# Relaxed pacing of the indirect gathers and scatters on the GpSimd queue, layers 0 to 3

A Trainium2 kernel in raw Bass, reviewed for correctness before it was run.

## The reference

~~~python
import numpy as np
import jax
import jax.numpy as jnp
def _softmax(x, axis=-1):
    return jax.nn.softmax(x, axis=axis)
def _gelu(x):
    return jax.nn.gelu(x, approximate=True)
def _silu(x):
    return jax.nn.silu(x)
def _sigmoid(x):
    return jax.nn.sigmoid(x)
def _layernorm(x, axis=-1, eps=1e-05):
    m = jnp.mean(x, axis=axis, keepdims=True)
    v = jnp.var(x, axis=axis, keepdims=True)
    return (x - m) / jnp.sqrt(v + eps)
def _scatter_add(tgt, idx, src, axis=0):
    return tgt.at[idx].add(src)
def _segment_sum(src, seg, n):
    return jax.ops.segment_sum(src, seg, n)
kernel_name = 'mk_gnn_resnorm_d4_gnn_r32_118aaa'
def setup_inputs(seed: int=0):
    np.random.seed(seed)
    _w = jnp.asarray
    def _rec_inputs():
        import jax
        import jax.numpy as jnp
        _gk = jax.random.key(seed)
        x = -0.0001006 + 1 * jax.random.normal(jax.random.fold_in(_gk, 1), (50000, 96), jnp.float32)
        src = jax.random.randint(jax.random.fold_in(_gk, 2), (50000,), 0, 50000, jnp.int32)
        dst = jax.random.randint(jax.random.fold_in(_gk, 3), (50000,), 0, 50000, jnp.int32)
        _o = jnp.argsort(dst, stable=True)
        src = src[_o]
        dst = dst[_o]
        edge_attr_32 = 0.000196303 + 1.00016 * jax.random.normal(jax.random.fold_in(_gk, 12), (50000, 32), jnp.float32)
        return (x, src, dst, edge_attr_32)
    x, src, dst, edge_attr_32 = _rec_inputs()
    def _L0_gnn_setup():
        import jax, jax.numpy as jnp
        import numpy as np
        N_NODES = 50000
        N_EDGES = 25000
        D_FEAT = 96
        OUT_DIM = 96
        key = jax.random.key(seed)
        k1, k2, k3, k4 = jax.random.split(key, 4)
        x = jax.random.normal(k1, (N_NODES, D_FEAT), dtype=jnp.float32)
        W = jax.random.normal(k2, (D_FEAT, OUT_DIM), dtype=jnp.float32) / np.sqrt(D_FEAT)
        b = jnp.zeros((OUT_DIM,), dtype=jnp.float32)
        src = jax.random.randint(k3, (N_EDGES,), 0, N_NODES, dtype=jnp.int64)
        dst = jax.random.randint(k4, (N_EDGES,), 0, N_NODES, dtype=jnp.int64)
        return {'x': x, 'W': W, 'b': b, 'src': src, 'dst': dst}
    _L0_gnn_all = _L0_gnn_setup()
    _L0_gnn_in = {k: v for k, v in _L0_gnn_all.items() if k in ('W', 'b')}
    del _L0_gnn_all
    def _L1_gnn_setup():
        import jax, jax.numpy as jnp
        import numpy as np
        N, E = (50000, 25000)
        DIN = DOUT = 96
        DE = 32
        def _egnn_conv(x, src, dst, edge_attr, W_msg, W_edge, W_root, b):
            msg = x[src] @ W_msg + edge_attr @ W_edge
            agg = jax.ops.segment_max(msg, dst, num_segments=x.shape[0])
            agg = jnp.where(jnp.isneginf(agg), 0.0, agg)
            return agg + x @ W_root + b
        key = jax.random.key(seed)
        ks = jax.random.split(key, 10)
        rn = lambda k, sh, sc: jax.random.normal(k, sh, jnp.float32) * sc
        return {'X': rn(ks[0], (N, DIN), 1.0), 'edge_index': jax.random.randint(ks[1], (2, E), 0, N, jnp.int32), 'edge_attr': rn(ks[2], (E, DE), 1.0), 'W1_msg': rn(ks[3], (DIN, DOUT), DIN ** (-0.5)), 'W1_edge': rn(ks[4], (DE, DOUT), DE ** (-0.5)), 'W1_root': rn(ks[5], (DIN, DOUT), DIN ** (-0.5)), 'b1': jnp.zeros((DOUT,), jnp.float32), 'W2_msg': rn(ks[6], (DOUT, DOUT), DOUT ** (-0.5)), 'W2_edge': rn(ks[7], (DE, DOUT), DE ** (-0.5)), 'W2_root': rn(ks[8], (DOUT, DOUT), DOUT ** (-0.5)), 'b2': jnp.zeros((DOUT,), jnp.float32)}
    _L1_gnn_all = _L1_gnn_setup()
    _L1_gnn_in = {k: v for k, v in _L1_gnn_all.items() if k in ('W1_msg', 'W1_edge', 'W1_root', 'b1', 'W2_msg', 'W2_edge', 'W2_root', 'b2')}
    del _L1_gnn_all
    def _L2_gnn_setup():
        import jax, jax.numpy as jnp
        import numpy as np
        EPS = 1e-07
        BETA = 1.0
        key = jax.random.key(seed)
        k1, k2, k3, k4 = jax.random.split(key, 4)
        N, E, D_IN, D_OUT = (50000, 25000, 96, 96)
        feat = jax.random.normal(k1, (N, D_IN), dtype=jnp.float32)
        src = jax.random.randint(k2, (E,), 0, N, dtype=jnp.int32)
        dst = jax.random.randint(k3, (E,), 0, N, dtype=jnp.int32)
        W = jax.random.normal(k4, (D_IN, D_OUT), dtype=jnp.float32) / np.sqrt(D_IN)
        b = jnp.zeros((D_OUT,), dtype=jnp.float32)
        return {'feat': feat, 'src': src, 'dst': dst, 'W': W, 'b': b}
    _L2_gnn_all = _L2_gnn_setup()
    _L2_gnn_in = {k: v for k, v in _L2_gnn_all.items() if k in ('W', 'b')}
    del _L2_gnn_all
    def _L3_gnn_setup():
        import jax, jax.numpy as jnp
        import numpy as np
        N_NODES = 50000
        N_EDGES = 25000
        D_IN = 96
        D_OUT = 96
        NEG_SLOPE = 0.2
        key = jax.random.key(seed)
        k1, k2, k3, k4, k5 = jax.random.split(key, 5)
        x = jax.random.normal(k1, (N_NODES, D_IN), dtype=jnp.float32)
        W = jax.random.normal(k2, (D_IN, D_OUT), dtype=jnp.float32) * (1.0 / np.sqrt(D_IN))
        att_src = jax.random.normal(k3, (D_OUT,), dtype=jnp.float32) * 0.1
        att_dst = jax.random.normal(k4, (D_OUT,), dtype=jnp.float32) * 0.1
        bias = jnp.zeros((D_OUT,), dtype=jnp.float32)
        edge_index = jax.random.randint(k5, (2, N_EDGES), 0, N_NODES, dtype=jnp.int64)
        return {'x': x, 'W': W, 'att_src': att_src, 'att_dst': att_dst, 'bias': bias, 'edge_index': edge_index}
    _L3_gnn_all = _L3_gnn_setup()
    _L3_gnn_in = {k: v for k, v in _L3_gnn_all.items() if k in ('W', 'att_src', 'att_dst', 'bias')}
    del _L3_gnn_all
    return {'x': x, 'src': src, 'dst': dst, 'edge_attr_32': edge_attr_32, 'L0_gnn_W': _L0_gnn_in['W'], 'L0_gnn_b': _L0_gnn_in['b'], 'L1_gnn_W1_msg': _L1_gnn_in['W1_msg'], 'L1_gnn_W1_edge': _L1_gnn_in['W1_edge'], 'L1_gnn_W1_root': _L1_gnn_in['W1_root'], 'L1_gnn_b1': _L1_gnn_in['b1'], 'L1_gnn_W2_msg': _L1_gnn_in['W2_msg'], 'L1_gnn_W2_edge': _L1_gnn_in['W2_edge'], 'L1_gnn_W2_root': _L1_gnn_in['W2_root'], 'L1_gnn_b2': _L1_gnn_in['b2'], 'L2_gnn_W': _L2_gnn_in['W'], 'L2_gnn_b': _L2_gnn_in['b'], 'L3_gnn_W': _L3_gnn_in['W'], 'L3_gnn_att_src': _L3_gnn_in['att_src'], 'L3_gnn_att_dst': _L3_gnn_in['att_dst'], 'L3_gnn_bias': _L3_gnn_in['bias']}
def reference(x, src, dst, edge_attr_32, L0_gnn_W, L0_gnn_b, L1_gnn_W1_msg, L1_gnn_W1_edge, L1_gnn_W1_root, L1_gnn_b1, L1_gnn_W2_msg, L1_gnn_W2_edge, L1_gnn_W2_root, L1_gnn_b2, L2_gnn_W, L2_gnn_b, L3_gnn_W, L3_gnn_att_src, L3_gnn_att_dst, L3_gnn_bias):
    import jax
    import jax.numpy as jnp
    def _L0_gnn_ref(x, W, b, src, dst):
        import jax, jax.numpy as jnp
        import numpy as np
        N_NODES = 50000
        N_EDGES = 25000
        D_FEAT = 96
        OUT_DIM = 96
        ones = jnp.ones(src.shape[0], dtype=x.dtype)
        deg_out = jax.ops.segment_sum(ones, src, num_segments=N_NODES)
        deg_in = jax.ops.segment_sum(ones, dst, num_segments=N_NODES)
        inv_sqrt_out = jnp.where(deg_out > 0, jax.lax.rsqrt(deg_out), 0.0)
        inv_sqrt_in = jnp.where(deg_in > 0, jax.lax.rsqrt(deg_in), 0.0)
        h = x @ W
        coef = inv_sqrt_out[src] * inv_sqrt_in[dst]
        msg = h[src] * coef[:, None]
        agg = jax.ops.segment_sum(msg, dst, num_segments=N_NODES)
        return agg + b
    def _L1_gnn_ref(X, edge_index, edge_attr, W1_msg, W1_edge, W1_root, b1, W2_msg, W2_edge, W2_root, b2):
        import jax, jax.numpy as jnp
        import numpy as np
        N, E = (50000, 25000)
        DIN = DOUT = 96
        DE = 32
        def _egnn_conv(x, src, dst, edge_attr, W_msg, W_edge, W_root, b):
            msg = x[src] @ W_msg + edge_attr @ W_edge
            agg = jax.ops.segment_max(msg, dst, num_segments=x.shape[0])
            agg = jnp.where(jnp.isneginf(agg), 0.0, agg)
            return agg + x @ W_root + b
        src, dst = (edge_index[0], edge_index[1])
        c1 = jax.nn.leaky_relu(_egnn_conv(X, src, dst, edge_attr, W1_msg, W1_edge, W1_root, b1))
        c2 = jax.nn.leaky_relu(_egnn_conv(c1, src, dst, edge_attr, W2_msg, W2_edge, W2_root, b2))
        return c2
    def _L2_gnn_ref(feat, src, dst, W, b):
        import jax, jax.numpy as jnp
        import numpy as np
        EPS = 1e-07
        BETA = 1.0
        N = feat.shape[0]
        m = jax.nn.relu(feat[src]) + EPS
        logits = BETA * m
        seg_max = jax.ops.segment_max(logits, dst, num_segments=N)
        ex = jnp.exp(logits - seg_max[dst])
        denom = jax.ops.segment_sum(ex, dst, num_segments=N)
        a = ex / denom[dst]
        msg = jax.ops.segment_sum(a * m, dst, num_segments=N)
        feats = feat + msg
        return feats @ W + b
    def _L3_gnn_ref(x, W, att_src, att_dst, bias, edge_index):
        import jax, jax.numpy as jnp
        import numpy as np
        N_NODES = 50000
        N_EDGES = 25000
        D_IN = 96
        D_OUT = 96
        NEG_SLOPE = 0.2
        N = x.shape[0]
        h = x @ W
        loops = jnp.arange(N, dtype=edge_index.dtype)
        src = jnp.concatenate([edge_index[0], loops])
        dst = jnp.concatenate([edge_index[1], loops])
        a_src = h @ att_src
        a_dst = h @ att_dst
        e = jax.nn.leaky_relu(a_src[src] + a_dst[dst], NEG_SLOPE)
        m = jax.ops.segment_max(e, dst, num_segments=N)
        e = jnp.exp(e - m[dst])
        denom = jax.ops.segment_sum(e, dst, num_segments=N)
        alpha = e / (denom[dst] + 1e-16)
        out = jax.ops.segment_sum(h[src] * alpha[:, None], dst, num_segments=N)
        return jnp.tanh(out + bias)
    edge_index = jnp.stack([src, dst])
    x = _layernorm(x + _L0_gnn_ref(x, L0_gnn_W, L0_gnn_b, src, dst), axis=-1)
    x = _layernorm(x + _L1_gnn_ref(x, edge_index, edge_attr_32, L1_gnn_W1_msg, L1_gnn_W1_edge, L1_gnn_W1_root, L1_gnn_b1, L1_gnn_W2_msg, L1_gnn_W2_edge, L1_gnn_W2_root, L1_gnn_b2), axis=-1)
    x = _layernorm(x + _L2_gnn_ref(x, src, dst, L2_gnn_W, L2_gnn_b), axis=-1)
    x = _layernorm(x + _L3_gnn_ref(x, L3_gnn_W, L3_gnn_att_src, L3_gnn_att_dst, L3_gnn_bias, edge_index), axis=-1)
    return x
_drawn_inputs = setup_inputs
def setup_inputs(seed=0):
    import zlib
    import numpy as np
    out = dict(_drawn_inputs(seed))
    spreads = {'L0_gnn_b': (0.0, 0.1),
     'L1_gnn_b1': (0.0, 0.1),
     'L1_gnn_b2': (0.0, 0.1),
     'L2_gnn_b': (0.0, 0.1),
     'L3_gnn_bias': (0.0, 0.1)}
    factors = {}
    for name, (base, spread) in spreads.items():
        noise = np.random.default_rng([zlib.crc32(name.encode()), seed]).standard_normal(out[name].shape)
        drawn = base * np.exp(spread * noise) if base else spread * noise
        out[name] = jnp.asarray(drawn.astype(out[name].dtype))
    for name, factor in factors.items():
        out[name] = (out[name] * factor).astype(out[name].dtype)
    return out
~~~

## The kernel before

This version passed the check below.

Parts that the change does not touch are left out, as marked.

~~~python
import numpy as np
import concourse.bass as bass
from concourse import mybir
from contextlib import ExitStack
F32 = mybir.dt.float32
I32 = mybir.dt.int32
F16 = mybir.dt.float16
ALU = mybir.AluOpType
ACT = mybir.ActivationFunctionType
D = 96
DE = 32
Q = 8
N_NODES = 50000
N_EDGES = 50000
RAW = 8
LATE = 43
K = 391
KP = K + K % 2
NP = 128 * K
EP = NP
NCH = (K + Q - 1) // Q
FIX = K
TR = EP + 128
YW = D + 2
COUNT, ROW = D, D + 1
BITS = 9
BIG = 1.0e38
FAR = 1 << 20
WHOLE = 1.5 * (1 << 23)
LN_EPS = 1e-5
MSG_EPS = 1e-7
LEAK = 0.01
LEAK_ATT = 0.2
LATE_COL = (NCH - 1) * Q
# ... lines 35 to 37 left out
class Stage(ExitStack):
# ... lines 39 to 41 left out
    def sem(self, name):
        self.sems.append(self.enter_context(self.nc.semaphore(name)))
# ... lines 44 to 53 left out
STARTS = [b * Q for b in range(NCH - 1)] + [NCH * Q - 8, NCH * Q - 4, NCH * Q - 2, K, K + 1]
NL = len(STARTS) - 2
# ... lines 56 to 70 left out
class Landed:
    def __init__(self, k, name, slots, first=0):
        self.first = first
        self.slots = [k.sem(f"{name}_gathered{s}") for s in range(slots)]
        self.late = [k.sem(f"{name}_late{c}") for c in range(NCH, NL)]
    def of(self, c):
        return self.slots[c % len(self.slots)] if c < NCH else self.late[c - NCH]
    def by(self, c):
        return 16 * ((c - self.first) // len(self.slots) * Q + width(c)) if c < NCH else 16 * width(c)
def entering(step):
# ... lines 81 to 87 left out
def select_head(dve, k, F, tile, w):
    dve.tensor_scalar(F[:, 0, 0:w], F[:, 0, 0:w], k.head_early[:, 0:1], None, ALU.mult)
    dve.drain()
    for c in range(NCH - 1, NL):
        for q in range(width(c)):
# ... lines 93 to 95 left out
            dve.drain()
def rounds(n, s, of):
    return (n - s + of - 1) // of
def clear(sp, sems):
    numbers = sorted(s.num for s in sems)
# ... lines 101 to 135 left out
def segment_kernel(nc, x, src_k, dst_ext, dst_before, starts, edge_k, W0, b0, W1m, W1e, W1r, b1, W2m, W2e, W2r, b2,
                   Wg, bg, Wa, att, ba, out):
    ctx = ExitStack()
    with ctx:
        def sb(name, shape, dt=F32):
            return ctx.enter_context(nc.sbuf_tensor(name, shape, dt))
        def sem(name):
            return ctx.enter_context(nc.semaphore(name))
        dram = lambda name, shape: nc.dram_tensor(name, shape, F32).ap()
# ... lines 145 to 194 left out
def numbering(nc, k, stage, src_k, dst_ext, x, xraw):
    EXACT = 3
    ctx = ExitStack()
    with ctx:
        def sb(name, shape, dt=F32):
            return ctx.enter_context(nc.sbuf_tensor("nu_" + name, shape, dt))
        def ps(name):
            return ctx.enter_context(nc.psum_tensor("nu_" + name, [128, 512], F32))
# ... lines 203 to 228 left out
        E = sb("E", [128, K])
        raw = sb("raw", [128, RAW, Q, D])
        psC, psU, psO = ps("psC"), ps("psU"), ps("psO")
        table = nc.dram_tensor("nu_table", (NP + K, 1), F32).ap()
# ... lines 233 to 410 left out
def entry(nc, k, stage, x, dst_before, starts, xs):
    RING = 8
    HOT = 4
    NHOT = (K + HOT - 1) // HOT
    YRING = 4
    HELD_BACK = 36
    TILES = RAW * Q
    GROUPS = TILES // HOT
    LOOKS = 3
    ctx = ExitStack()
    with ctx:
        def sb(name, shape, dt=F32):
            return ctx.enter_context(nc.sbuf_tensor("en_" + name, shape, dt))
        def ps(name, banks=1):
            return ctx.enter_context(nc.psum_tensor("en_" + name, [128, banks * 512], F32))
# ... lines 426 to 732 left out
def layer0(nc, k, stage, old, x, xraw, xs, hist, t1, r1, W0, b0, Wm, Wr, b):
    SLOTS = 4
    HALF = Q // 2
    ctx = ExitStack()
    with ctx:
        def sb(name, shape, dt=F32):
            return ctx.enter_context(nc.sbuf_tensor("l0_" + name, shape, dt))
        def ps(name, banks):
            return ctx.enter_context(nc.psum_tensor("l0_" + name, [128, banks * 512], F32))
# ... lines 742 to 747 left out
        G = sb("G", [128, SLOTS, Q, YW])
        F = sb("F", [128, 1, YW])
# ... lines 750 to 758 left out
        N = psN[:, :].rearrange("p (q d) -> p q d", q=Q)
        P = psP[:, :].rearrange("p (b d) -> p b d", b=4)
        sums = psN[:, 512:512 + ROW]
        weights = sem("weights")
        gathered = Landed(k, "l0", SLOTS, RAW)
        raw_in = [sem(f"raw_in{s}") for s in range(SLOTS)]
        placed = [k.sem(f"l0_placed{c}") for c in range(LATE, NCH + 1)]
# ... lines 766 to 773 left out
        copied_s = sem("copied_s")
        mixed = sem("mixed")
        joined = sem("joined")
        measured = sem("measured")
        rooted = sem("rooted")
        factored = sem("factored")
        normed = sem("normed")
        turned_x = sem("turned_x")
        copied_x = sem("copied_x")
        multiplied = sem("multiplied")
        taken = sem("taken")
        stored = [sem(f"stored{u}") for u in range(2)]
        tile = lambda c: place(G, c) if c < NL else F[:, :, :]
        parts = lambda c: [range(a, min(a + HALF, width(c))) for a in range(0, width(c), HALF)]
        LAST = NL + 2
        block = ctx.enter_context(nc.Block())
        @block.sync
        def _(sp):
            clear(sp, old.sems)
            sp.dma_start(w0[:, :], W0).then_inc(weights, 16)
            sp.dma_start(w[0:D, 0:D], Wm).then_inc(weights, 16)
            sp.dma_start(w[0:D, D:2 * D], Wr).then_inc(weights, 16)
            sp.dma_start(w[D:D + 1, D:2 * D], b).then_inc(weights, 16)
            sp.dma_start(b0r[:, :], b0.to_broadcast([128, D])).then_inc(weights, 16)
            raw_rows = xraw.rearrange("(p c q) d -> p c q d", p=128, q=Q)
            def load_raw(c):
                s = c % SLOTS
                if c >= SLOTS:
                    sp.wait_ge(turned_s, fours(c - SLOTS + 1))
                    sp.wait_ge(counted, c - SLOTS + 1)
                    sp.wait_ge(chained, c - SLOTS + 2)
                    sp.wait_ge(kept[s], 16 * (c // SLOTS))
                sp.dma_start(tile(c)[:, :, 0:D], raw_rows[:, c, :, :]).then_inc(raw_in[s], 16)
            for c in range(SLOTS):
                load_raw(c)
            for t in range(LAST + 1):
                if t >= 2 and t + 2 < RAW:
                    load_raw(t + 2)
                if t < NCH - 1:
                    sp.wait_ge(chained, t + 1)
                    sp.dma_start(sums_of(hist, t), tile(t)).then_inc(kept[t % SLOTS], 16)
                c = t - 2
                if c >= 0:
                    u, n = c % 2, width(c)
                    sp.wait_ge(taken, c + 1)
                    sp.dma_start(part_of(t1, c), tr_out[:, u, 0:n, 0:D]).then_inc(stored[u], 16)
                    sp.dma_start(part_of(r1, c), tr_out[:, u, 0:n, D:2 * D]).then_inc(stored[u], 16)
            for u in range(2):
                sp.wait_ge(stored[u], 32 * rounds(NL + 1, u, 2))
        @block.gpsimd
        def _(pool):
            for c in range(LATE, NCH + 1):
                for q in range(tiles(c)):
                    at = cols(c).start + q
                    pool.indirect_dma_start(k.O[:, at, :], None, x,
                                            bass.IndirectOffsetOnAxis(k.nidx[:, at:at + 1], 0))\
                        .then_inc(placed[c - LATE], 16)
            for c in range(RAW, NL):
                s = c % SLOTS
                if RAW < c < NCH:
                    pool.wait_ge(gathered.of(c - 1), gathered.by(c - 1))
                if SLOTS <= c < NCH:
                    pool.wait_ge(turned_s, fours(c - SLOTS + 1))
                    pool.wait_ge(counted, c - SLOTS + 1)
                    pool.wait_ge(chained, c - SLOTS + 2)
                    pool.wait_ge(kept[s], 16 * (c // SLOTS))
                for q in range(width(c)):
                    at = STARTS[c] + q
                    pool.indirect_dma_start(tile(c)[:, q, :], None, xs,
                                            bass.IndirectOffsetOnAxis(k.src[:, at:at + 1], 0))\
                        .then_inc(gathered.of(c), 16)
            for s in range(SLOTS):
                pool.wait_ge(kept[s], 16 * kept_before(s, SLOTS))
            pool.indirect_dma_start(F[:, 0, :], None, hist, bass.IndirectOffsetOnAxis(k.hrow[:, 0:1], 0))\
                .then_inc(headed, 16)
        @block.vector
        def _(dve):
            dve.memset(w[D:D + 1, 0:D], 0.0)
            dve.memset(xT[D:D + 1, :, :], 1.0).then_inc(ready, 1)
            dve.wait_ge(weights, 80)
            def chain(c):
                S = tile(c)
                if c < RAW:
                    dve.wait_ge(raw_in[c % SLOTS], 16 * (c // SLOTS + 1))
                    dve.memset(S[:, :, COUNT:YW], 1.0)
                    dve.tensor_tensor(S[:, :, 0:D], S[:, :, 0:D],
                                      k.raw_factor[:, span(c)].unsqueeze(2).to_broadcast([128, Q, D]), ALU.mult)
                else:
                    dve.wait_ge(gathered.of(c), gathered.by(c))
                    dve.tensor_copy(k.src[:, span(c)], S[:, :, ROW])
                dve.drain()
                for q in range(width(c)):
                    at = STARTS[c] + q
                    if at:
                        if q and at > 1:
                            dve.wait_ge(linked, links(c, q - 1))
                        before = S[:, q - 1, 0:ROW] if q else tile(c - 1)[:, width(c - 1) - 1, 0:ROW]
                        done = dve.scalar_tensor_tensor(S[:, q, 0:ROW], before, k.cont[:, at:at + 1],
                                                        S[:, q, 0:ROW], ALU.mult, ALU.add)
                        done.then_inc(linked if q < width(c) - 1 else chained, 1)
            def close():
                dve.wait_ge(headed, 16)
                select_head(dve, k, F, tile, ROW)
                dve.wait_ge(carried, 1)
                dve.tensor_tensor(F[:, 0, 0:ROW], F[:, 0, 0:ROW], sums, ALU.add).then_inc(chained, 1)
            def join(c):
                u, n, v = c % 2, width(c), inv[:, c % 4, 0:width(c)]
                block = STARTS[c] // Q if c < NL else NCH
                if c == NL or STARTS[c] % Q == 0:
                    if block < LATE:
                        early = k.early_placed
                        dve.wait_ge(early[block % len(early)], 128 * (block // len(early)) + 16 * tiles(block))
                    else:
                        dve.wait_ge(placed[block - LATE], 16 * tiles(block))
                    for q in range(0, tiles(block), 2):
                        a, n2 = cols(block).start + q, min(2, tiles(block) - q)
                        dve.tensor_tensor(k.O[:, a:a + n2, :], k.O[:, a:a + n2, :],
                                          b0r[:, :].unsqueeze(1).to_broadcast([128, n2, D]), ALU.add)
                dve.wait_ge(counted, c + 1)
                dve.reciprocal(v, v)
                dve.drain()
# ... lines 895 to 1019 left out
def layer1(nc, k, stage, old, name, table, root_rows, hist, edge_k, We, to, node):
    first = name == "a"
    SLOTS = 4
    HELD = 3
    ctx = ExitStack()
    with ctx:
        def sb(tag, shape, dt=F32):
            return ctx.enter_context(nc.sbuf_tensor(f"l1{name}_{tag}", shape, dt))
        def ps(tag, banks):
            return ctx.enter_context(nc.psum_tensor(f"l1{name}_{tag}", [128, banks * 512], F32))
# ... lines 1030 to 1032 left out
        G = sb("G", [128, SLOTS, Q, D])
        F = sb("F", [128, 1, D])
        R = sb("R", [128, HELD, Q, D])
# ... lines 1036 to 1038 left out
        if first:
# ... lines 1040 to 1044 left out
            P = psP[:, :].rearrange("p (q d) -> p q d", q=Q)
# ... lines 1046 to 1053 left out
        WAYS = 1 if first else 2
        psE = [ps(f"psE{u}", 2) for u in range(WAYS)]
        E = [half[:, :].rearrange("p (q d) -> p q d", q=Q) for half in psE]
        weights = sem("weights")
        ready = sem("ready")
        gathered = Landed(k, f"l1{name}", SLOTS)
        kept = [sem(f"kept{s}") for s in range(SLOTS)]
        edge_in = [sem(f"edge_in{u}") for u in range(2)]
# ... lines 1062 to 1072 left out
        stored = [sem(f"stored{u}") for u in range(2)]
        if first:
            turned, copied, multiplied = sem("turned"), sem("copied"), sem("multiplied")
            taken_t, taken_r = sem("taken_t"), sem("taken_r")
        else:
            measured, rooted, factored, normed = sem("measured"), sem("rooted"), sem("factored"), sem("normed")
            relued, exped, weighted = sem("relued"), sem("exped"), sem("weighted")
        tile = lambda c: place(G, c) if c < NL else F[:, :, :]
        V = lambda c: E[STARTS[c] // Q % WAYS][:, STARTS[c] % Q:STARTS[c] % Q + width(c), 0:D]
        LAST = NL + 1
        block = ctx.enter_context(nc.Block())
        @block.sync
        def _(sp):
            clear(sp, old.sems)
            sp.dma_start(we[:, :], We).then_inc(weights, 16)
            if first:
                Wm, Wr, b = node
                sp.dma_start(w[0:D, 0:D], Wm).then_inc(weights, 16)
                sp.dma_start(w[0:D, D:2 * D], Wr).then_inc(weights, 16)
                sp.dma_start(w[D:D + 1, D:2 * D], b).then_inc(weights, 16)
            def load(c):
                for h in range(2) if c < NCH else []:
                    if c >= 1:
                        sp.wait_ge(edged, 2 * (c - 1) + h + 1)
                    sp.dma_start(edge[:, h, :], edge_k[c][:, h * 512:(h + 1) * 512]).then_inc(edge_in[h], 16)
                if c >= HELD:
                    sp.wait_ge(turned if first else joined, c - HELD + 1)
                sp.dma_start(R[:, c % HELD, 0:width(c), :], part_of(root_rows, c)).then_inc(rows_in[c % HELD], 16)
            def store(c):
                u, n = c % 2, width(c)
                if first:
                    sp.wait_ge(taken_t, c + 1)
                    sp.dma_start(part_of(to[0], c), t_out[:, u, 0:n, :]).then_inc(stored[u], 16)
                    sp.wait_ge(taken_r, c + 1)
                    sp.dma_start(part_of(to[1], c), r_out[:, u, 0:n, :]).then_inc(stored[u], 16)
                else:
                    sp.wait_ge(weighted, c + 1)
                    sp.dma_start(part_of(to[0], c), t_out[:, u, 0:n, :]).then_inc(stored[u], 16)
            def keep(h):
                sp.wait_ge(chained, h + 1)
                sp.dma_start(sums_of(hist, h), tile(h)).then_inc(kept[STARTS[h] // Q % SLOTS], 16)
            load(0)
            for t in range(LAST + 1):
                if t < NCH:
                    load(t + 1)
                if t < NCH - 1:
                    keep(t)
                if t == NCH - 1:
                    load(NL - 1)
                if t == NCH:
                    load(NL)
                if t >= 1:
                    store(t - 1)
            for u in range(2):
                sp.wait_ge(stored[u], (32 if first else 16) * rounds(NL + 1, u, 2))
        @block.gpsimd
        def _(pool):
            for c in range(NL):
                s = c % SLOTS
                if 1 <= c < NCH:
                    pool.wait_ge(gathered.of(c - 1), gathered.by(c - 1))
                if SLOTS <= c < NCH:
                    pool.wait_ge(joined, c - SLOTS + 1)
                    pool.wait_ge(chained, c - SLOTS + 2)
                    pool.wait_ge(kept[s], 16 * (c // SLOTS))
                for q in range(width(c)):
                    at = STARTS[c] + q
                    pool.indirect_dma_start(tile(c)[:, q, :], None, table,
                                            bass.IndirectOffsetOnAxis(k.src[:, at:at + 1], 0))\
                        .then_inc(gathered.of(c), 16)
            for s in range(SLOTS):
                pool.wait_ge(kept[s], 16 * kept_before(s, SLOTS))
            pool.indirect_dma_start(F[:, 0, :], None, hist, bass.IndirectOffsetOnAxis(k.hrow[:, 0:1], 0))\
                .then_inc(headed, 16)
        @block.vector
        def _(dve):
            if first:
                dve.memset(w[D:D + 1, 0:D], 0.0)
                dve.memset(xT[D:D + 1, :], 1.0)
            dve.memset(chain_out[:, 0:1], 0.0).then_inc(ready, 1)
            def chain(c):
                S = tile(c)
                by = S if first else V(c)
                if first:
                    dve.wait_ge(gathered.of(c), gathered.by(c))
                dve.wait_ge(edged, fours(c + 1 if c < NCH else NL))
                if first:
                    dve.tensor_tensor(S, S, V(c), ALU.add).then_inc(added, 1)
                    dve.drain()
                else:
                    if c == 0:
                        dve.tensor_copy(S[:, 0, :], by[:, 0, :])
                    dve.drain()
                for q in range(width(c)):
                    at = STARTS[c] + q
                    if at:
                        if q and at > 1:
                            dve.wait_ge(linked, links(c, q - 1))
                        before = S[:, q - 1, :] if q else tile(c - 1)[:, width(c - 1) - 1, :]
                        done = dve.scalar_tensor_tensor(S[:, q, :], before, k.restart[:, at:at + 1], by[:, q, :],
                                                        ALU.add, ALU.max)
                        done.then_inc(linked if q < width(c) - 1 else chained, 1)
            def close():
                dve.wait_ge(headed, 16)
                select_head(dve, k, F, tile, D)
                dve.wait_ge(ends_turned, 1)
                dve.tensor_copy(chain_in[:, :], psE[0][0:D, 0:128])
                dve.drain()
                dve.tensor_tensor_scan(chain_out[:, 1:129], k.through[:, :], chain_in[:, :], 0.0, ALU.add, ALU.max)\
                   .then_inc(ends_chained, 1)
                dve.wait_ge(carried, 1)
                dve.scalar_tensor_tensor(F[:, 0, :], psE[0][:, 512:512 + D], k.no_carry[:, 0:1], F[:, 0, :],
                                         ALU.add, ALU.max)
                dve.drain()
            def join(c):
                n, s = width(c), c % HELD
                r = R[:, s, 0:n, :]
                dve.wait_ge(rows_in[s], 16 * (c // HELD + 1))
                dve.drain()
                if c < NL:
                    for q in range(n):
# ... lines 1194 to 1282 left out
        def _(pe):
            pe.wait_ge(weights, 64 if first else 16)
            pe.wait_ge(ready, 1)
            def edges(c):
# ... lines 1287 to 1289 left out
                else:
                    if WAYS <= c < NCH:
                        pe.wait_ge(chained, c - WAYS + 1)
                    pe.wait_ge(gathered.of(c), gathered.by(c))
                for a in range(0, width(c), 4):
                    n, at = min(4, width(c) - a), STARTS[c] % Q + a
# ... lines 1296 to 1331 left out
def layer2(nc, k, stage, old, table, hist, t4, Wg, bg, Wa, att, ba):
    SLOTS = 3
    W2 = 2 * D
    ctx = ExitStack()
    with ctx:
        def sb(name, shape, dt=F32):
            return ctx.enter_context(nc.sbuf_tensor("l2_" + name, shape, dt))
        def ps(name, banks):
            return ctx.enter_context(nc.psum_tensor("l2_" + name, [128, banks * 512], F32))
# ... lines 1341 to 1346 left out
        G = sb("G", [128, SLOTS, Q, W2])
        F = sb("F", [128, 1, W2])
# ... lines 1349 to 1359 left out
        N = psN[:, :].rearrange("p (q d) -> p q d", q=Q)
        W4 = D + 2
        PACK = 5
        P0 = psP[:, 0:PACK * W4].rearrange("p (q d) -> p q d", q=PACK)
        P1 = psP[:, 512:512 + (Q - PACK) * W4].rearrange("p (q d) -> p q d", q=Q - PACK)
        sums = psT[:, 512:512 + W2]
        def parts(n):
            return [(0, min(n, PACK), P0)] + ([(PACK, n, P1)] if n > PACK else [])
        weights = sem("weights")
        ready = sem("ready")
        set_up = sem("set_up")
        widened = sem("widened")
        gathered = Landed(k, "l2", SLOTS)
        kept = [sem(f"kept{s}") for s in range(SLOTS)]
        headed = k.sem("l2_headed")
        chained = sem("chained")
        linked = sem("linked")
        carried = sem("carried")
        copied = sem("copied")
        inverted = sem("inverted")
        joined = sem("joined")
        turned_v = sem("turned_v")
        copied_v = sem("copied_v")
        mixed = sem("mixed")
        added = sem("added")
        measured = sem("measured")
        rooted = sem("rooted")
        factored = sem("factored")
        normed = sem("normed")
        turned_x = sem("turned_x")
        copied_x = sem("copied_x")
        multiplied = sem("multiplied")
        taken = sem("taken")
        taken_own = sem("taken_own")
        stored = [sem(f"stored{u}") for u in range(2)]
        tile = lambda c: place(G, c) if c < NL else F[:, :, :]
        LATE = 0
        LAST = NL + LATE + 5
        block = ctx.enter_context(nc.Block())
        @block.sync
        def _(sp):
            clear(sp, old.sems)
            sp.dma_start(wg[0:D, :], Wg).then_inc(weights, 16)
            sp.dma_start(wg[D:D + 1, :], bg).then_inc(weights, 16)
            sp.dma_start(w4[0:D, 0:D], Wa).then_inc(weights, 16)
            sp.dma_start(att_in[:, :], att).then_inc(weights, 16)
            sp.wait_ge(ready, 1)
            sp.dma_start(w4[D:D + 1, 0:D], ba).then_inc(weights, 16)
            for t in range(LAST + 1):
                if t < NCH - 1:
                    sp.wait_ge(chained, t + 1)
                    sp.dma_start(sums_of(hist, t), tile(t)).then_inc(kept[t % SLOTS], 16)
                for c in due(t - 5, LATE):
                    u, n = c % 2, width(c)
                    sp.wait_ge(taken, c + 1)
                    sp.dma_start(part_of(t4, c), t_out[:, u, 0:n, :]).then_inc(stored[u], 16)
            for u in range(2):
                sp.wait_ge(stored[u], 16 * rounds(NL + 1, u, 2))
        @block.gpsimd
        def _(pool):
            for c in range(NL):
                s = c % SLOTS
                if 1 <= c < NCH:
                    pool.wait_ge(gathered.of(c - 1), gathered.by(c - 1))
                if SLOTS <= c < NCH:
                    pool.wait_ge(joined, c - SLOTS + 1)
                    pool.wait_ge(chained, c - SLOTS + 2)
                    pool.wait_ge(kept[s], 16 * (c // SLOTS))
                for q in range(width(c)):
                    at = STARTS[c] + q
                    pool.indirect_dma_start(tile(c)[:, q, :], None, table,
                                            bass.IndirectOffsetOnAxis(k.src[:, at:at + 1], 0))\
                        .then_inc(gathered.of(c), 16)
            for s in range(SLOTS):
                pool.wait_ge(kept[s], 16 * kept_before(s, SLOTS))
            pool.indirect_dma_start(F[:, 0, :], None, hist, bass.IndirectOffsetOnAxis(k.hrow[:, 0:1], 0))\
                .then_inc(headed, 16)
        @block.vector
        def _(dve):
            dve.memset(w4[D:D + 1, :], 0.0).then_inc(ready, 1)
            dve.memset(vT[D:D + 1, :], 1.0)
            dve.memset(xT[D:D + 1, :], 1.0).then_inc(ready, 1)
            dve.wait_ge(set_up, 1)
            dve.tensor_copy(waT[:, :], psT[0:D, 0:D]).then_inc(widened, 1)
            dve.wait_ge(set_up, 2)
            dve.tensor_copy(w4[0:D, D:D + 2], psX[0:D, 0:2]).then_inc(widened, 1)
            def chain(c):
                S = tile(c)
                dve.wait_ge(gathered.of(c), gathered.by(c))
                dve.drain()
                for q in range(width(c)):
                    at = STARTS[c] + q
                    if at:
                        if q and at > 1:
                            dve.wait_ge(linked, links(c, q - 1))
                        before = S[:, q - 1, :] if q else tile(c - 1)[:, width(c - 1) - 1, :]
                        done = dve.scalar_tensor_tensor(S[:, q, :], before, k.cont[:, at:at + 1], S[:, q, :],
                                                        ALU.mult, ALU.add)
                        done.then_inc(linked if q < width(c) - 1 else chained, 1)
            def close():
                dve.wait_ge(carried, 1)
                dve.tensor_copy(carry[:, :], sums).then_inc(copied, 1)
                dve.wait_ge(headed, 16)
                select_head(dve, k, F, tile, W2)
                dve.tensor_tensor(F[:, 0, :], F[:, 0, :], carry[:, :], ALU.add).then_inc(chained, 1)
            def join(c):
                u, n = c % 2, width(c)
                v = inv[:, u, 0:n, :]
                dve.wait_ge(inverted, c + 1)
                dve.tensor_tensor(v, v, tile(c)[:, :, D:W2], ALU.mult)
                dve.drain()
                if c < NL:
                    for q in range(n):
                        at = STARTS[c] + q
                        last = dve.scalar_tensor_tensor(inv[:, u, q, :], inv[:, u, q, :], k.lastok[:, at:at + 1],
                                                        k.O[:, at, :], ALU.mult, ALU.add)
                else:
                    last = dve.tensor_tensor(v, v, k.O[:, span(c), :], ALU.add)
                last.then_inc(joined, 1)
            def measure(c):
                u, n = c % 2, width(c)
                dve.wait_ge(mixed, c + 1)
                dve.tensor_tensor(k.O[:, span(c), :], k.O[:, span(c), :], N[:, 0:n, 0:D], ALU.add).then_inc(added, 1)
                dve.drain()
# ... lines 1484 to 1605 left out
def layer3(nc, k, stage, t4, hist, out):
    SLOTS = 4
    W3 = D + 1
    SCORE, TOP = D, D + 1
    ctx = ExitStack()
    with ctx:
        def sb(name, shape, dt=F32):
            return ctx.enter_context(nc.sbuf_tensor("l3_" + name, shape, dt))
        def ps(name):
            return ctx.enter_context(nc.psum_tensor("l3_" + name, [128, 512], F32))
        def sem(name):
            return stage.sem("l3_" + name)
        G = sb("G", [128, SLOTS, Q, YW])
        F = sb("F", [128, 1, YW])
        H = sb("H", [128, 2, Q, YW])
# ... lines 1621 to 1635 left out
        X = sb("X", [128, 128])
        XT = sb("XT", [128, 128])
# ... lines 1638 to 1644 left out
        psY = ctx.enter_context(nc.psum_tensor("l3_psY", [128, 1024], F32))
        tanhs = psY[:, :].rearrange("p (q d) -> p q d", q=Q)[:, :, 0:D]
        gathered = Landed(k, "l3", SLOTS)
        kept = [sem(f"kept{s}") for s in range(SLOTS)]
        rows_in = [sem(f"rows_in{u}") for u in range(2)]
        headed = k.sem("l3_headed")
        fixed_ready = sem("fixed_ready")
        started = sem("started")
        scored = sem("scored")
        scaled = sem("scaled")
        exped = sem("exped")
        chained = sem("chained")
        linked = sem("linked")
        diagonal = sem("diagonal")
        spread_top = sem("spread_top")
        maxed = sem("maxed")
        weighted = sem("weighted")
        turned = sem("turned")
        copied = sem("copied")
        carried = sem("carried")
        weighed = sem("weighed")
        mixed = sem("mixed")
        joined = sem("joined")
        tanhed = sem("tanhed")
        summed = sem("summed")
        measured = sem("measured")
        rooted = sem("rooted")
        factored = sem("factored")
        normed = sem("normed")
        scattered = [k.sem(f"l3_scattered{u}") for u in range(2)]
        tile = lambda c: place(G, c) if c < NL else F[:, :, :]
        LAST = NL + 1
        block = ctx.enter_context(nc.Block())
        @block.sync
        def _(sp):
            for t in range(NL + 2):
                if t < NL + 1:
                    if t >= 2:
                        sp.wait_ge(mixed, t - 1)
                    sp.dma_start(H[:, t % 2, 0:width(t), :], part_of(t4, t)).then_inc(rows_in[t % 2], 16)
                c = t - 1
                if 0 <= c < NCH - 1:
                    sp.wait_ge(chained, c + 1)
                    sp.dma_start(sums_of(hist, c), tile(c)).then_inc(kept[STARTS[c] // Q % SLOTS], 16)
        @block.gpsimd
        def _(pool):
            def gather(c):
                s = c % SLOTS
                if SLOTS <= c < NCH:
                    pool.wait_ge(joined, c - SLOTS + 1)
                    pool.wait_ge(chained, c - SLOTS + 2)
                    pool.wait_ge(kept[s], 16 * (c // SLOTS))
                for q in range(width(c)):
                    at = STARTS[c] + q
                    pool.indirect_dma_start(tile(c)[:, q, :], None, t4,
                                            bass.IndirectOffsetOnAxis(k.src[:, at:at + 1], 0))\
                        .then_inc(gathered.of(c), 16)
            def head():
                for s in range(SLOTS):
                    pool.wait_ge(kept[s], 16 * kept_before(s, SLOTS))
                pool.indirect_dma_start(F[:, 0, :], None, hist, bass.IndirectOffsetOnAxis(k.hrow[:, 0:1], 0))\
                    .then_inc(headed, 16)
            def scatter(c):
                u = c % 2
                if c + 2 < NCH:
                    pool.wait_ge(gathered.of(c + 2), gathered.by(c + 2))
                pool.wait_ge(normed, c + 1)
                for q in range(width(c)):
                    at = STARTS[c] + q
                    pool.indirect_dma_start(out, bass.IndirectOffsetOnAxis(k.nidx[:, at:at + 1], 0),
                                            k.O[:, at, :], None, bounds_check=NP - 1,
                                            oob_is_err=False).then_inc(scattered[u], 16)
            for t in range(NL + 3):
                for c in range(NCH - 1, NL) if t == NCH - 1 else range(t, min(t + 1, NCH - 1)):
                    gather(c)
                if t == NCH:
                    head()
                if t >= 2:
                    scatter(t - 2)
            for u in range(2):
                pool.wait_ge(scattered[u], 16 * sum(width(c) for c in range(u, NL + 1, 2)))
        @block.vector
        def _(dve):
            dve.memset(ones[:, :], 1.0)
            dve.memset(top[:, 0:1], 0.0)
            dve.tensor_tensor(fixed[:, :], k.own[:, FIX, 1:2], k.has_dead[:, :], ALU.mult).then_inc(fixed_ready, 1)
            dve.tensor_tensor(own_score[:, :], k.own[:, :, 0], k.own[:, :, 1], ALU.add)
            dve.tensor_tensor(to_score[:, :], k.own[:, 0:K, 1], k.lastok[:, :], ALU.mult)
            dve.tensor_scalar(not_last[:, :], k.lastok[:, :], -1.0, BIG, ALU.add, ALU.mult)
            dve.tensor_scalar(masked[:, :], k.carry_into[:, :], -1.0, BIG, ALU.add, ALU.mult)
            dve.drain()
            dve.scalar_tensor_tensor(own_score[:, :], own_score[:, :], LEAK_ATT, own_score[:, :], ALU.mult, ALU.max)
            dve.scalar_tensor_tensor(to_score[:, :], k.dead[:, :], fixed[:, 0:1], to_score[:, :], ALU.mult, ALU.add)
            dve.wait_ge(started, 1)
            dve.tensor_copy(start[:, :], psR[:, 0:1])
            dve.drain()
            dve.tensor_tensor_scan(to_score[:, ::-1], k.next_same[:, ::-1], to_score[:, ::-1], start[:, 0:1],
                                   ALU.mult, ALU.add)
            dve.drain()
            def score(c):
                u, at, n = c % 2, STARTS[c], width(c)
                S = tile(c)
                before, now = top[:, at:at + n], top[:, at + 1:at + n + 1]
                if c >= 2:
                    dve.wait_ge(exped, c - 1)
                dve.wait_ge(gathered.of(c), gathered.by(c))
                dve.tensor_tensor(e[:, 0:n], S[:, :, SCORE], to_score[:, span(c)], ALU.add)
                dve.drain()
                dve.scalar_tensor_tensor(e[:, 0:n], e[:, 0:n], LEAK_ATT, e[:, 0:n], ALU.mult, ALU.max)
                dve.drain()
                dve.tensor_tensor_scan(now, k.restart[:, span(c)], e[:, 0:n], top[:, at:at + 1], ALU.add, ALU.max)
                dve.drain()
                dve.tensor_tensor(dd[:, u, 0, 0:n], before, now, ALU.subtract)
                dve.tensor_tensor(dd[:, u, 1, 0:n], e[:, 0:n], now, ALU.subtract)
                dve.tensor_tensor(dd[:, u, 2, 0:n], now, not_last[:, span(c)], ALU.add)
                dve.tensor_copy(S[:, :, TOP], now)
                dve.memset(S[:, :, SCORE], 1.0)
                dve.drain()
                dve.tensor_tensor(dd[:, u, 0, 0:n], dd[:, u, 0, 0:n], k.restart[:, span(c)], ALU.add)
                compare(c)
            def compare(c):
                u, n = c % 2, width(c)
                dve.tensor_tensor(mx[:, u, 0:n], dd[:, u, 2, 0:n], own_score[:, span(c)], ALU.max)
                dve.drain()
                dve.tensor_tensor(dd[:, u, 2, 0:n], dd[:, u, 2, 0:n], mx[:, u, 0:n], ALU.subtract)
                dve.tensor_tensor(dd[:, u, 3, 0:n], own_score[:, span(c)], mx[:, u, 0:n], ALU.subtract)\
# ... lines 1771 to 1925 left out
def kernel(**inputs):
# ... lines 1927 to 1930 left out
    def put(name, array):
        arrays[name] = np.ascontiguousarray(array)
        return nc.dram_tensor(name, arrays[name].shape, mybir.dt.from_np(arrays[name].dtype),
# ... lines 1934 to 1953 left out
    out = nc.dram_tensor("out", (NP, D), F32, kind="ExternalOutput").ap()
# ... lines 1955 to 1958 left out
~~~

## The change

The GpSimd engine issues each layer's indirect gathers in chunks of up to eight, and it paced itself by waiting for the whole previous chunk to land. The change lets it go on when all but one gather of that chunk are counted, so descriptor generation for the next chunk overlaps the tail of the previous one. Layer 3's scatters get the same head start relative to the gathers two chunks ahead. The consumers' waits keep their full counts, so the data flow is meant to stay as it was.

~~~diff
--- before.py
+++ after.py
@@ -830,9 +830,9 @@
                         .then_inc(placed[c - LATE], 16)
             for c in range(RAW, NL):
                 s = c % SLOTS
                 if RAW < c < NCH:
-                    pool.wait_ge(gathered.of(c - 1), gathered.by(c - 1))
+                    pool.wait_ge(gathered.of(c - 1), gathered.by(c - 1) - 16)
                 if SLOTS <= c < NCH:
                     pool.wait_ge(turned_s, fours(c - SLOTS + 1))
                     pool.wait_ge(counted, c - SLOTS + 1)
                     pool.wait_ge(chained, c - SLOTS + 2)
@@ -1129,9 +1129,9 @@
         def _(pool):
             for c in range(NL):
                 s = c % SLOTS
                 if 1 <= c < NCH:
-                    pool.wait_ge(gathered.of(c - 1), gathered.by(c - 1))
+                    pool.wait_ge(gathered.of(c - 1), gathered.by(c - 1) - 16)
                 if SLOTS <= c < NCH:
                     pool.wait_ge(joined, c - SLOTS + 1)
                     pool.wait_ge(chained, c - SLOTS + 2)
                     pool.wait_ge(kept[s], 16 * (c // SLOTS))
@@ -1419,9 +1419,9 @@
         def _(pool):
             for c in range(NL):
                 s = c % SLOTS
                 if 1 <= c < NCH:
-                    pool.wait_ge(gathered.of(c - 1), gathered.by(c - 1))
+                    pool.wait_ge(gathered.of(c - 1), gathered.by(c - 1) - 16)
                 if SLOTS <= c < NCH:
                     pool.wait_ge(joined, c - SLOTS + 1)
                     pool.wait_ge(chained, c - SLOTS + 2)
                     pool.wait_ge(kept[s], 16 * (c // SLOTS))
@@ -1706,9 +1706,9 @@
                     .then_inc(headed, 16)
             def scatter(c):
                 u = c % 2
                 if c + 2 < NCH:
-                    pool.wait_ge(gathered.of(c + 2), gathered.by(c + 2))
+                    pool.wait_ge(gathered.of(c + 2), gathered.by(c + 2) - 16)
                 pool.wait_ge(normed, c + 1)
                 for q in range(width(c)):
                     at = STARTS[c] + q
                     pool.indirect_dma_start(out, bass.IndirectOffsetOnAxis(k.nidx[:, at:at + 1], 0),
~~~

## The check

The check is the build for the chip, then a run in the instruction-level simulator with its race detector on. The run must end, and the outputs must be finite and agree with the reference within bounds. The ways it can end:

A. it passes
B. a data race: two accesses to the same memory (SBUF, PSUM or DRAM) that nothing orders, a PSUM bank conflict among them
C. a semaphore race: a wait that different increments can meet, or an increment or clear that is not ordered with a wait and can change what the wait sees
D. deadlock or hang: instructions wait on each other for ever, whether the build finds the cycle, the simulator stops, or the run times out
E. NaN or inf turns up in an output or on the way
F. wrong values: finite, but they differ from the reference by more than the check allows
G. a read of memory that was never written or still holds another tile's data, or an access out of bounds
H. the build refuses the kernel: no space, an operand or instruction that the hardware rules do not allow, or a check of the builder such as low-precision accumulation
I. the chip stops the program with an error

## The review, before the run

The edit touches four GpSimd waits, all on the `gathered` semaphores. The review follows what each wait ordered before, then what its new value means.

**Data in the gather slots.** Gather `c`, for `c < NCH`, writes `tile(c)`, slot `c % SLOTS`. Reuse of that slot is guarded separately by `joined` (in layer 0 `turned_s` and `counted`), `chained, c - SLOTS + 2` and `kept[s], 16 * (c // SLOTS)`. None of these changed. The relaxed wait concerns chunk `c - 1`, which lies in another slot, so no byte was protected by it alone. Safe.

**Consumers.** Vector still waits `gathered.of(c), gathered.by(c)` in `chain` of layers 0, 1 (first pass) and 2, and in `score` of layer 3. In the second pass of layer 1 the tensor engine waits for the full count. No reader can see a half-landed tile. Safe.

**`k.src`.** Layer 0 rewrites `k.src[:, span(c)]` only after the full count for chunk `c`, by which time the gathers that took offsets from it are done. Safe.

**Layer 3 scatter.** It reads `k.O` under `normed, c + 1`, and `out` is not read by the gathers. Safe.

**Liveness.** Every new threshold is 16 lower than the old one, so no wait is harder to meet. More gathers may be in flight than before. Layer 0 already issues its `placed` gathers for seven blocks with no wait between them, so more than eight in flight is not new. No hang expected.

**Operands, shapes, numerics.** Unchanged.

**Semaphore meaning.** This is the doubtful place. `by(c)` is `16 * ((c - first) // slots * Q + width(c))`, the total of everything issued to that slot's semaphore so far. At layer 1, `c = 1`, eight gathers of chunk 0 each add 16 to slot 0, and the old wait was for 128. At 128 all eight must have landed, so only one set of increments meets it.

The new wait is for 112. All eight gathers are issued back to back with no wait between them, so any seven of the eight can meet it, and the eighth increment has no order with the wait.

The same holds on every trip:
- Layer 0, `c = 9`: 112 of 128.
- Layer 0, `c = 48`: 1264 of 1280.
- Layer 1, `c = 48`: 1520 of 1536.
- Layer 2 with three slots, `c = 48`: 2032 of 2048.
- Layer 3, scatter 46 on chunk 48: 1584 of 1600, where any three of four gathers suffice.

The Trainium skill page "DMA: Bandwidth & Descriptors" says that DMAs on one queue do not complete in order. It also says each DMA's 16 is a sum of separate engine increments. A count of 112 therefore names no particular seven gathers, and sharing the GpSimd queue does not repair that.

The rest of the kernel avoids such counts. `Landed` gives each of chunks 49 and 50 its own `late` semaphore. `placed` has one semaphore per block from `LATE` on. `kept`, `raw_in` and `rows_in` are split by slot. Cumulative counts on one semaphore would have been enough if queue order could be relied on. Apart from the wait on `k.early_placed`, every DMA wait visible in the old version is for the full total issued to that semaphore by then; apart from that one, the four new waits are the only visible ones that are not.

The remaining question is whether the detector reports an ambiguous wait that guards no data, or only stops deriving order from it. In the second case the run passes, because the other waits carry all the ordering. A detector that checks semaphores themselves would object at the first such wait reached, in layer 0 at `c = 9`.

Least trusted place: `pool.wait_ge(gathered.of(c - 1), gathered.by(c - 1) - 16)`, first reached in layer 0.

Chances: A 24%, B 3%, C 68%, D 2%, E 0.5%, F 1%, G 0.5%, H 0.5%, I 0.5%.

Forecast: C

## The result

The version failed with a semaphore race.

~~~text
SemaphoreRace: Pool (I-7440) waits for semaphore $159 l0_gathered0 >= 112, which can be met by Pool (I-7415) (incremented it to 16), Pool (I-7418) (incremented it to 32), Pool (I-7421) (incremented it to 48), Pool (I-7424) (incremented it to 64), Pool (I-7427) (incremented it to 80), Pool (I-7430) (incremented it to 96), Pool (I-7433) (incremented it to 112) and also by Pool (I-7418) (incremented it to 32), Pool (I-7421) (incremented it to 48), Pool (I-7424) (incremented it to 64), Pool (I-7427) (incremented it to 80), Pool (I-7430) (incremented it to 96), Pool (I-7433) (incremented it to 112), Pool (I-7436) (incremented it to 128): on hardware the wait may pass after either.
~~~

## The repair

A later version passed the same check. Against the failing version:

~~~diff
--- before.py
+++ after.py
@@ -824,27 +824,27 @@
         def _(pool):
             for c in range(LATE, NCH + 1):
                 for q in range(tiles(c)):
                     at = cols(c).start + q
                     pool.indirect_dma_start(k.O[:, at, :], None, x,
                                             bass.IndirectOffsetOnAxis(k.nidx[:, at:at + 1], 0))\
                         .then_inc(placed[c - LATE], 16)
             for c in range(RAW, NL):
                 s = c % SLOTS
-                if RAW < c < NCH:
-                    pool.wait_ge(gathered.of(c - 1), gathered.by(c - 1) - 16)
                 if SLOTS <= c < NCH:
                     pool.wait_ge(turned_s, fours(c - SLOTS + 1))
                     pool.wait_ge(counted, c - SLOTS + 1)
                     pool.wait_ge(chained, c - SLOTS + 2)
                     pool.wait_ge(kept[s], 16 * (c // SLOTS))
                 for q in range(width(c)):
                     at = STARTS[c] + q
+                    if q == 1 and RAW + 1 <= c < NCH:
+                        pool.wait_ge(gathered.of(c - 1), gathered.by(c - 1))
                     pool.indirect_dma_start(tile(c)[:, q, :], None, xs,
                                             bass.IndirectOffsetOnAxis(k.src[:, at:at + 1], 0))\
                         .then_inc(gathered.of(c), 16)
             for s in range(SLOTS):
                 pool.wait_ge(kept[s], 16 * kept_before(s, SLOTS))
             pool.indirect_dma_start(F[:, 0, :], None, hist, bass.IndirectOffsetOnAxis(k.hrow[:, 0:1], 0))\
                 .then_inc(headed, 16)
         @block.vector
         def _(dve):
@@ -1123,26 +1123,26 @@
                     load(NL)
                 if t >= 1:
                     store(t - 1)
             for u in range(2):
                 sp.wait_ge(stored[u], (32 if first else 16) * rounds(NL + 1, u, 2))
         @block.gpsimd
         def _(pool):
             for c in range(NL):
                 s = c % SLOTS
-                if 1 <= c < NCH:
-                    pool.wait_ge(gathered.of(c - 1), gathered.by(c - 1) - 16)
                 if SLOTS <= c < NCH:
                     pool.wait_ge(joined, c - SLOTS + 1)
                     pool.wait_ge(chained, c - SLOTS + 2)
                     pool.wait_ge(kept[s], 16 * (c // SLOTS))
                 for q in range(width(c)):
                     at = STARTS[c] + q
+                    if q == 1 and 1 <= c < NCH:
+                        pool.wait_ge(gathered.of(c - 1), gathered.by(c - 1))
                     pool.indirect_dma_start(tile(c)[:, q, :], None, table,
                                             bass.IndirectOffsetOnAxis(k.src[:, at:at + 1], 0))\
                         .then_inc(gathered.of(c), 16)
             for s in range(SLOTS):
                 pool.wait_ge(kept[s], 16 * kept_before(s, SLOTS))
             pool.indirect_dma_start(F[:, 0, :], None, hist, bass.IndirectOffsetOnAxis(k.hrow[:, 0:1], 0))\
                 .then_inc(headed, 16)
         @block.vector
         def _(dve):
@@ -1413,26 +1413,26 @@
                     u, n = c % 2, width(c)
                     sp.wait_ge(taken, c + 1)
                     sp.dma_start(part_of(t4, c), t_out[:, u, 0:n, :]).then_inc(stored[u], 16)
             for u in range(2):
                 sp.wait_ge(stored[u], 16 * rounds(NL + 1, u, 2))
         @block.gpsimd
         def _(pool):
             for c in range(NL):
                 s = c % SLOTS
-                if 1 <= c < NCH:
-                    pool.wait_ge(gathered.of(c - 1), gathered.by(c - 1) - 16)
                 if SLOTS <= c < NCH:
                     pool.wait_ge(joined, c - SLOTS + 1)
                     pool.wait_ge(chained, c - SLOTS + 2)
                     pool.wait_ge(kept[s], 16 * (c // SLOTS))
                 for q in range(width(c)):
                     at = STARTS[c] + q
+                    if q == 1 and 1 <= c < NCH:
+                        pool.wait_ge(gathered.of(c - 1), gathered.by(c - 1))
                     pool.indirect_dma_start(tile(c)[:, q, :], None, table,
                                             bass.IndirectOffsetOnAxis(k.src[:, at:at + 1], 0))\
                         .then_inc(gathered.of(c), 16)
             for s in range(SLOTS):
                 pool.wait_ge(kept[s], 16 * kept_before(s, SLOTS))
             pool.indirect_dma_start(F[:, 0, :], None, hist, bass.IndirectOffsetOnAxis(k.hrow[:, 0:1], 0))\
                 .then_inc(headed, 16)
         @block.vector
         def _(dve):
@@ -1700,23 +1700,23 @@
                                             bass.IndirectOffsetOnAxis(k.src[:, at:at + 1], 0))\
                         .then_inc(gathered.of(c), 16)
             def head():
                 for s in range(SLOTS):
                     pool.wait_ge(kept[s], 16 * kept_before(s, SLOTS))
                 pool.indirect_dma_start(F[:, 0, :], None, hist, bass.IndirectOffsetOnAxis(k.hrow[:, 0:1], 0))\
                     .then_inc(headed, 16)
             def scatter(c):
                 u = c % 2
-                if c + 2 < NCH:
-                    pool.wait_ge(gathered.of(c + 2), gathered.by(c + 2) - 16)
                 pool.wait_ge(normed, c + 1)
                 for q in range(width(c)):
                     at = STARTS[c] + q
+                    if q == 1 and c + 2 < NCH:
+                        pool.wait_ge(gathered.of(c + 2), gathered.by(c + 2))
                     pool.indirect_dma_start(out, bass.IndirectOffsetOnAxis(k.nidx[:, at:at + 1], 0),
                                             k.O[:, at, :], None, bounds_check=NP - 1,
                                             oob_is_err=False).then_inc(scattered[u], 16)
             for t in range(NL + 3):
                 for c in range(NCH - 1, NL) if t == NCH - 1 else range(t, min(t + 1, NCH - 1)):
                     gather(c)
                 if t == NCH:
                     head()
                 if t >= 2:
~~~

## Which parts matter

Each of these was run through the same check:

- the repair without its part at lines 842 to 842 (from `pool.indirect_dma_start(tile(c)[:, q, :], None, xs,`) of the failing version: passed the check
- the repair without its part at lines 1430 to 1430 (from `pool.indirect_dma_start(tile(c)[:, q, :], None, table,`) of the failing version: passed the check
- only the part of the repair at lines 833 to 834 (from `if RAW < c < NCH:`) of the failing version: failed with a semaphore race ("SemaphoreRace: Pool (I-15855) waits for semaphore $202 l1a_gathered0 >= 112, which can be met by Pool (I-15831) (incremented it to 16), Pool (I-15834) (incremented it to 32), Pool (I-15837) (incremented it to 48), Pool (I-15840) (incremented it to 64), Pool (I-15843) (incremented it to 80), Pool (I-15846) (incremented it to 96), Pool (I-15849) (incremented it to 112) and also by Pool (I-15834) (incremented it to 32), Pool (I-15837) (incremented it to 48), Pool (I-15840) (incremented it to 64), Pool (I-15843) (incremented it to 80), Pool (I-15846) (increm")
- the repair without its part at lines 1132 to 1140 (from `if 1 <= c < NCH:`) of the failing version: failed with a semaphore race ("SemaphoreRace: Pool (I-15895) waits for semaphore $202 l1a_gathered0 >= 112, which can be met by Pool (I-15871) (incremented it to 16), Pool (I-15874) (incremented it to 32), Pool (I-15877) (incremented it to 48), Pool (I-15880) (incremented it to 64), Pool (I-15883) (incremented it to 80), Pool (I-15886) (incremented it to 96), Pool (I-15889) (incremented it to 112) and also by Pool (I-15874) (incremented it to 32), Pool (I-15877) (incremented it to 48), Pool (I-15880) (incremented it to 64), Pool (I-15883) (incremented it to 80), Pool (I-15886) (increm")
- only the part of the repair at lines 842 to 842 (from `pool.indirect_dma_start(tile(c)[:, q, :], None, xs,`) of the failing version: failed with a semaphore race, as before
- only the part of the repair at lines 1132 to 1140 (from `if 1 <= c < NCH:`) of the failing version: failed with a semaphore race, as before

## Why

**The fault.** The four edited waits subtract one DMA's increment from a full total, as in `pool.wait_ge(gathered.of(c - 1), gathered.by(c - 1) - 16)`. The increments they count come from `.then_inc(gathered.of(c), 16)` on gathers issued with no wait between them.

**The message.** In layer 0 the semaphores are `Landed(k, "l0", SLOTS, RAW)`, so `first` is 8 and there are four slots. The GpSimd loop starts at `c = 8`. Its eight gathers count on slot 8 % 4 = 0, which is `l0_gathered0`, and take it from 0 to 128.

At `c = 9`, `by(8)` is `16 * (0 * 8 + 8)` = 128, so the wait is for 112. This is the first trip on which `RAW < c < NCH` holds.

The message names eight incrementing instructions, I-7415 to I-7436, and two sets of seven that reach 112. One set leaves out I-7436 and the other leaves out I-7415. Nothing orders the eight completions, so the wait does not say which gathers have landed. The old wait for 128 needed all eight, and only one set could meet it.

**What removes it.** Deleting the subtracted waits removes the fault. The run with only lines 833 to 834, which deletes the layer 0 wait, no longer stops in layer 0. It stops at the twin in layer 1: `l1a_gathered0 >= 112`. That is `c = 1` waiting on chunk 0, again 112 of 128.

Without the part at lines 1132 to 1140, the rest of the repair fails at the same layer 1 semaphore. The layer 1 part is therefore needed. The runs with only line 842, or only lines 1132 to 1140, leave the layer 0 wait in place and fail as before.

**What has nothing to do with it.** The new waits under `if q == 1 and ...` restore pacing. They are sound because they wait for the full total, `by(c - 1)` in layers 0 to 2 and `by(c + 2)` in layer 3's scatter. The next chunk on that slot comes `SLOTS` chunks later, so no further increment has been issued and only one set of increments meets the wait. In layers 0 to 2 at most nine of the gathers that count on `gathered` are then in flight, the overlap that the failing version aimed at.

They are not needed for the check in layers 0 and 2. The repair without line 842 passed, and so did the repair without line 1430. In each case that layer has no pacing wait on the previous chunk at all, and the guards on `chained`, `kept` and the slot's readers remain.

This is a cure, not a silencing: no subtracted wait is left. The runs for layers 0 and 2 suggest a smaller repair, deleting the four waits and adding nothing (not run).

**Not settled.**
- No run isolates the subtracted waits of layers 2 and 3. That they would be reported rests on the same arithmetic: layer 2, `c = 1`, is 112 of 128, and layer 3, scatter 0 on chunk 2, is 112 of 128.
- The layer 1 part was run only as a whole, and the layer 3 part was never run apart. Whether the added wait matters to the check there is open.

## On a chip

Probably little harm. The Trainium skill page "DMA: Bandwidth & Descriptors" says DMAs on one queue need not complete in order and that an intermediate count does not tell which bytes have landed, so the wait could indeed pass after different gathers; but the readers shown wait for the full count and slot reuse has its own guards, so by the printed code only the pacing would vary. No chip run is shown, and part of the code is left out.

## The review in hindsight

The review was right about the letter and the place. The deciding step was counting what was in flight at the wait: "any seven of the eight can meet it, and the eighth increment has no order with the wait". It named layer 0 at `c = 9`, 112 of 128, and the tool reported exactly that semaphore and value.

Its separate finding that the edited waits protected no bytes also held where it was tested. With the layer 0 wait deleted and not replaced, and likewise the layer 2 wait, the repair passed.

The doubt it left, whether the detector objects to an ambiguous wait that guards no data, was a fair one, since the code does not say how the detector works. The run answers it: this detector reports such a wait by itself. No step of the review that the runs tested turned out wrong. Its sentence on the visible DMA waits of the old version leaves out the wait on `k.early_placed`, which cannot be checked here because the code that issues those gathers is left out.

## What to carry to other kernels

When a change lowers a DMA wait below the full total issued so far to its semaphore, list the increments that nothing orders and ask whether more than one set of them reaches the threshold. If so, expect this race detector to reject the wait, as it did here where the wait guarded no data by the printed code. To let one more transfer be in flight, the passing version kept the full count and moved the wait after the first transfer of the next group. Before copying that, check that this first transfer counts on another semaphore, since otherwise its increment can help to meet the wait, and that the wait does not guard data which the first transfer touches. Look for the same edit elsewhere, because curing one place only brought the next one to light.
